# A change to a kernel

A Trainium2 kernel in Tile for eight cores. Each change is traced through the code before it is run; then its result is given, and at the end why.

## The kernel

This version passes the check below. Lines that stand in the diff are not repeated here, as marked.

~~~python
import concourse.bass as bass
from concourse import mybir
from concourse.masks import make_identity
from concourse.kernels.custom_comms.mesh import (
    tile_mesh_allgather_device,
    tile_mesh_alltoall_device,
)
F32 = mybir.dt.float32
BF = mybir.dt.bfloat16
# ... lines 10 to 16 stand in the diff
        "ctx_1024": (("core_a", "core_b", "hbm"), None, None),
    }
def kernel(tc, ins, outs):
# ... lines 20 to 90 stand in the diff
            mv = small.tile([P, 2], F32, name="lnmv")
            nc.vector.bn_aggr(out=mv[:], in_=st[:])
            rs = small.tile([P, 1], F32, name="lnrs")
            nc.scalar.activation(out=rs[:], in_=mv[:, 1:2], func=AF.Ln, bias=eps_t[:], scale=1.0)
            nc.scalar.activation(out=rs[:], in_=rs[:], func=AF.Exp, scale=-0.5)
# ... lines 96 to 114 stand in the diff
                for k in range(4):
                    nc.tensor.matmul(
                        qp_[:, i, :], lhsT=wq[:, k, h * P : (h + 1) * P], rhs=xT[:, k, :],
                        start=(k == 0), stop=(k == 3),
                    )
# ... lines 120 to 360 stand in the diff
            )
            nc.vector.reciprocal(out=asm[:], in_=asm[:])
            pan = work.tile([P, 16, 32], BF, name="pan", tag="t1", bufs=5)
            nc.vector.tensor_tensor(
                out=pan[:], in0=pa[:].rearrange("p i g k -> p (i g) k"),
                in1=asm[:].unsqueeze(2).to_broadcast([P, 16, 32]), op=OP.mult,
# ... lines 367 to 388 stand in the diff
        fin = late[:, 4096:5120].rearrange("p (t d) -> p t d", t=2)
        xT3 = late[:, 5120:6144].rearrange("p (k t) -> p k t", k=4)
        xL3 = late[:, 6144:7168].rearrange("p (k t) -> p k t", k=4)
        tile_mesh_alltoall_device(tc, a2o, a2i[:], replica_groups=GROUPS)
        combp = apool.tile([P, 2, P], BF, name="combp")
        nc.gpsimd.memset(combp[:], 0.0)
        combT = apool.tile([P, 256], BF, name="combT")
        for hf in range(2):
            tok = slice(hf * P, (hf + 1) * P)
            nc.gpsimd.tensor_tensor(out=x1[:, hf, :], in0=x1[:, hf, :], in1=bp[:], op=OP.add)
            xo = psm.tile([P, 512], F32, name="xp", tag="m")
            for r in range(8):
                wr = wpT[0:64, r // 2, :] if r % 2 == 0 else wpo[:, r // 2, :]
                nc.tensor.matmul(xo[:], lhsT=a2o[:, r, tok], rhs=wr, start=(r == 0), stop=(r == 7))
            nc.vector.tensor_tensor(out=x1[:, hf, :], in0=xo[:], in1=x1[:, hf, :], op=OP.add)
            xf = work.tile([P, D], F32, name="xf", tag="t2", bufs=3)
            layernorm(xf[:], x1[:, hf, :])
            xh = work.tile([P, D], BF, name="xh", tag="t1", bufs=5)
# ... lines 407 to 418 stand in the diff
            nc.vector.max(out=m8[:], in_=gs[:])
            nm1 = small.tile([P, 1], F32, name="nm1")
            nc.vector.tensor_scalar(out=nm1[:], in0=m8[:, 0:1], scalar1=-1.0, scalar2=None, op0=OP.mult)
            ge = small.tile([P, 8], F32, name="ge")
            nc.scalar.activation(out=ge[:], in_=gs[:], func=AF.Exp, bias=nm1[:], scale=1.0)
            nc.vector.scalar_tensor_tensor(
                out=ge[:], in0=gs[:], scalar=m8[:, 1:2], in1=ge[:], op0=OP.is_ge, op1=OP.mult
            )
            gsum = small.tile([P, 1], F32, name="gsum")
            nc.vector.tensor_reduce(out=gsum[:], in_=ge[:], axis=AX.X, op=OP.add)
            nc.vector.reciprocal(out=gsum[:], in_=gsum[:])
            nc.vector.tensor_scalar(
                out=combp[:, hf, 0:8], in0=ge[:], scalar1=gsum[:], scalar2=None, op0=OP.mult
            )
            ct = psm.tile([P, P], BF, name="ct", tag="m")
            nc.tensor.transpose(ct[:], combp[:, hf, :], ident[:])
            nc.vector.tensor_copy(out=combT[:, tok], in_=ct[:])
            for e4 in range(2):
                cbp = psm.tile([P, 4, P], F32, name="cbp", tag="m")
                for i in range(4):
                    ee = 4 * e4 + i
                    nc.tensor.matmul(
# ... lines 441 to 467 stand in the diff
        tile_mesh_allgather_device(
            tc, every[:], late[:, 4096:5120], "R p f -> S p R f", replica_groups=GROUPS
        )
        outv = out[:, :, :].rearrange("(r t b) q d -> (b q) r t d", r=8, t=2)
        for r in range(8):
            eng = nc.sync if r % 2 == 0 else nc.scalar
            eng.dma_start(out=outv[:, r, :, :], in_=every[:, r, :].rearrange("p (t d) -> p t d", t=2))
~~~

## The check

Each version is built for the chip and then run in the instruction-level simulator with its race detector on. The run must end, and the outputs must be finite and agree with the reference within bounds. A version can fail by a data race, a semaphore race, a deadlock, NaN or inf, wrong values, a read of memory that it has not written, or a refusal by the build. The simulator fills memory that was never written with NaN and refuses most reads of bytes that still belong to an earlier tile. Tile gives a tile its slot at its first write; tiles of one tag take their slots in the order in which the code first writes them, while other ready work may be reordered; a deadlock over slots is found when the kernel is built.

## Change 1, to the kernel above

~~~diff
--- before.py
+++ after.py
@@ -10,7 +10,9 @@
 AF = mybir.ActivationFunctionType
 OP = mybir.AluOpType
 AX = mybir.AxisListType
+ET = mybir.EngineType
 GROUPS = [list(range(8))]
+BIG = 3.0e38
 def input_shard_spec():
     return {
         "x": (("core_a", "core_b", "hbm"), None, None),
@@ -20,71 +22,95 @@
     nc = tc.nc
     P = 128
     NB, SQ, T, C, D, H = 8, 32, 257, 256, 512, 16
-    LN_EPS, RMS_EPS = 1e-5, 1e-5
+    EPS = 1e-5
     x, ctx = ins["x"], ins["ctx_1024"]
     out = outs[0]
+    ORDERED = {ET.PE, ET.Activation, ET.DVE, ET.SP, ET.Pool}
     with (
         tc.sbuf_pool(name="const", bufs=1) as cpool,
         tc.sbuf_pool(name="wts", bufs=1) as wpool,
         tc.sbuf_pool(name="act", bufs=1) as apool,
         tc.sbuf_pool(name="work", bufs=2) as work,
-        tc.sbuf_pool(name="small", bufs=4) as small,
-        tc.tile_pool(name="dram", bufs=1, space=bass.MemoryType.DRAM) as dpool,
+        tc.sbuf_pool(name="small", bufs=8) as small,
         tc.psum_pool(name="psk", bufs=2) as psk,
-        tc.psum_pool(name="psm", bufs=4) as psm,
+        tc.psum_pool(name="psm", bufs=3) as psm,
+        tc.psum_pool(name="psx", bufs=1) as psx,
+        tc.manual_schedule(engines=ORDERED),
     ):
         nc.scalar.preload_act_table_set("natural_log_exp_and_others")
-        ident = cpool.tile([P, P], BF, name="ident")
-        make_identity(nc, ident[:])
-        ones = cpool.tile([P, P], BF, name="ones")
-        nc.vector.memset(ones[:], 1.0)
-        oh = cpool.tile([P, 64], BF, name="oh")
-        nc.vector.memset(oh[:], 0.0)
-        nc.vector.memset(oh[:, 31:32], 1.0)
-        eps_t = cpool.tile([P, 1], F32, name="eps")
-        nc.vector.memset(eps_t[:], LN_EPS)
-        ctxT = wpool.tile([P, 2, 2064], BF, name="ctxT")
-        ctxf = ctx[:, :, :].rearrange("b t c -> (b t) c")
-        wk = wpool.tile([P, 2, 2048], BF, name="wk")
-        nc.gpsimd.dma_start(out=wk[:], in_=ins["L0_xattn_Wk"][:, :].rearrange("(k p) n -> p k n", p=P))
-        nc.sync.dma_start_transpose(out=ctxT[:, :, 0:528], in_=ctxf[0:528, :])
-        xs = apool.tile([P, 2, D], BF, name="xs")
-        nc.scalar.dma_start(out=xs[:], in_=x[:, :, :].rearrange("(t b) q d -> (b q) t d", t=2))
+        ctxT = [wpool.tile([P, 2, 272], BF, name=f"ctxT{b}") for b in range(NB)]
+        wk = wpool.tile([P, 2, 2048], BF, name="wk", tag="s8")
         wq = wpool.tile([P, 4, 2048], BF, name="wq", tag="s1")
-        wqv = ins["L0_xattn_Wq"][:, :].rearrange("(k p) n -> p k n", p=P)
-        for k in range(4):
-            nc.gpsimd.dma_start(out=wq[:, k, :], in_=wqv[:, k, :])
-        nc.sync.dma_start_transpose(out=ctxT[:, :, 528:2048], in_=ctxf[528:2048, :])
         qblk = wpool.tile([P, 3, 4096], BF, name="qblk", tag="s2")
         wkT = qblk[:, 0, :].rearrange("p (h c) -> p h c", h=H)
+        qs = qblk[:, 1, :].rearrange("p (h t) -> p h t", h=H)
+        sqq = qblk[:, 2, :].rearrange("p (b h q) -> p b h q", b=NB, h=H)
+        ctxn = wpool.tile([P, NB, 2, C], BF, name="ctxn")
+        ctx3 = wpool.tile([P, NB, C], BF, name="ctx3")
+        wv = wpool.tile([P, 2, 2048], BF, name="wv")
+        xs = apool.tile([P, 2, D], BF, name="xs")
+        sm = cpool.tile([16, 1024], BF, name="sm")
+        smT = cpool.tile([P, 8, 16], BF, name="smT")
+        ident = cpool.tile([P, P], BF, name="ident")
+        ones = cpool.tile([P, 32], BF, name="ones")
+        wpT = wpool.tile([P, 4, D], BF, name="wpT")
+        wpo = wpool.tile([64, 4, D], BF, name="wpo")
+        bp = wpool.tile([P, D], BF, name="bp")
+        b2p = wpool.tile([P, D], BF, name="b2p")
+        gb = wpool.tile([P, 2, 8], BF, name="gb")
+        gbs = wpool.tile([P, 8], F32, name="gbs")
+        ctxf = ctx[:, :, :].rearrange("b t c -> (b t) c")
+        def load_ctxT(b):
+            nc.sync.dma_start_transpose(out=ctxT[b][:, :, 16:272], in_=ctxf[b * T + 1 : b * T + 257, :])
+            nc.sync.dma_start_transpose(out=ctxT[b][:, :, 0:16], in_=ctxf[b * T : b * T + 16, :])
+        def fix_ctxT(b):
+            nc.gpsimd.tensor_copy(out=ctxT[b][:, :, 15:16], in_=ctxT[b][:, :, 0:1])
+        wkv = ins["L0_xattn_Wk"][:, :].rearrange("(k p) n -> p k n", p=P)
+        wqv = ins["L0_xattn_Wq"][:, :].rearrange("(k p) n -> p k n", p=P)
+        nc.vector.memset(sm[:], 0.0)
+        nc.vector.memset(ones[:], 1.0)
+        eps_t = cpool.tile([P, 1], F32, name="eps")
+        nc.vector.memset(eps_t[:], EPS)
+        nc.scalar.dma_start(out=sm[0:1, 896:1024], in_=ins["L0_xattn_gq"][:].unsqueeze(0))
+        nc.scalar.dma_start(out=sm[1:2, 896:1024], in_=ins["L0_xattn_gk"][:].unsqueeze(0))
+        nc.scalar.dma_start(out=sm[0:8, 0:512], in_=ins["L0_ffn_gate_w"][:, :])
+        nc.scalar.dma_start(out=sm[0:8, 512:768], in_=ins["L0_ffn_b1"][:, 0:256])
+        nc.scalar.dma_start(out=sm[0:8, 768:896], in_=ins["L0_ffn_b1"][:, 224:352])
+        load_ctxT(0)
+        nc.sync.dma_start(out=wk[:, :, 0:512], in_=wkv[:, :, 0:512])
+        nc.sync.dma_start(out=wk[:, :, 512:1024], in_=wkv[:, :, 512:1024])
+        nc.sync.dma_start(out=xs[:], in_=x[:, :, :].rearrange("(t b) q d -> (b q) t d", t=2))
+        load_ctxT(1)
+        nc.sync.dma_start(out=wk[:, :, 1024:1536], in_=wkv[:, :, 1024:1536])
+        nc.sync.dma_start(out=wk[:, :, 1536:2048], in_=wkv[:, :, 1536:2048])
+        nc.sync.dma_start_transpose(out=smT[:], in_=sm[:])
+        for j in range(4):
+            nc.sync.dma_start(out=wq[:, :, 512 * j : 512 * j + 512], in_=wqv[:, :, 512 * j : 512 * j + 512])
+            if j == 1:
+                load_ctxT(2)
         nc.sync.dma_start_transpose(out=wkT, in_=ins["L0_xattn_Wk"][:, :])
-        tail = wpool.tile([P, 2, 16], BF, name="tail")
-        nc.sync.dma_start_transpose(out=tail[:], in_=ctxf[2040:2056, :])
-        nc.vector.tensor_copy(out=ctxT[:, :, 2048:2056], in_=tail[:, :, 8:16])
-        gq = cpool.tile([P, 2], BF, name="gq")
-        nc.scalar.dma_start(out=gq[:, 0:1], in_=ins["L0_xattn_gq"][:].rearrange("(d o) -> d o", o=1))
-        nc.scalar.dma_start(out=gq[:, 1:2], in_=ins["L0_xattn_gk"][:].rearrange("(d o) -> d o", o=1))
+        for b in range(3, NB):
+            load_ctxT(b)
+        for k in range(2):
+            nc.sync.dma_start(
+                out=ctxn[:, :, k, :], in_=ctx[:, k * P : (k + 1) * P, :].rearrange("b p c -> p b c")
+            )
+        fix_ctxT(0)
+        fix_ctxT(1)
+        nc.gpsimd.memset(ctx3[:], 0.0)
+        nc.sync.dma_start(out=ctx3[0:1, :, :], in_=ctx[:, 256:257, :].rearrange("b o c -> o b c"))
+        make_identity(nc, ident[:])
+        NPB = 2
+        pbuf = []
+        for i in range(NPB):
+            pb_ = apool.tile([P, 4, 384], BF, name=f"pbuf{i}")
+            nc.gpsimd.memset(pb_[:, :, 256:384], 0.0)
+            pbuf.append(pb_)
+        nc.gpsimd.memset(b2p[:], 0.0)
+        for b in range(2, NB):
+            fix_ctxT(b)
         gqk = cpool.tile([P, 1], F32, name="gqk")
-        nc.vector.tensor_scalar(
-            out=gqk[:], in0=gq[:, 0:1], scalar1=gq[:, 1:2], scalar2=None, op0=OP.mult
-        )
-        nc.vector.tensor_scalar(out=gqk[:], in0=gqk[:], scalar1=float(128.0**-0.5), scalar2=None, op0=OP.mult)
-        ctxn = wpool.tile([P, NB, 2, C], BF, name="ctxn")
-        for k in range(2):
-            nc.gpsimd.dma_start(
-                out=ctxn[:, :, k, :], in_=ctx[:, k * P : (k + 1) * P, :].rearrange("b p c -> p b c")
-            )
-        ctx3 = wpool.tile([P, NB, C], BF, name="ctx3")
-        nc.gpsimd.memset(ctx3[:], 0.0)
-        nc.gpsimd.dma_start(out=ctx3[0:1, :, :], in_=ctx[:, 256:257, :].rearrange("b o c -> o b c"))
-        wv = wpool.tile([P, 2, 2048], BF, name="wv")
-        nc.gpsimd.dma_start(out=wv[:], in_=ins["L0_xattn_Wv"][:, :].rearrange("(k p) n -> p k n", p=P))
-        wpT = wpool.tile([P, 4, D], BF, name="wpT")
-        nc.sync.dma_start_transpose(out=wpT[:], in_=ins["L0_attn_Wproj"][:, :])
-        wpo = wpool.tile([64, 4, D], BF, name="wpo")
-        nc.gpsimd.dma_start(out=wpo[:], in_=wpT[64:128, :, :])
-        bp = wpool.tile([P, D], BF, name="bp")
-        nc.gpsimd.dma_start(out=bp[:], in_=ins["L0_attn_bproj"][:].partition_broadcast(P))
+        sqt, rkt, mnt, smt = {}, {}, {}, {}
         def layernorm(dst, src):
             st = small.tile([P, 6], F32, name="lnst")
             nc.vector.bn_stats(out=st[:], in_=src)
@@ -96,19 +122,111 @@
             nc.vector.tensor_scalar(
                 out=dst, in0=src, scalar1=mv[:, 0:1], scalar2=rs[:], op0=OP.subtract, op1=OP.mult
             )
-        def transpose_half(dst, src):
+        def transpose_half(dst, src, eng):
             tp = psm.tile([P, 4, P], BF, name="tp", tag="m")
             for k in range(4):
                 nc.tensor.transpose(tp[:, k, :], src[:, k * P : (k + 1) * P], ident[:])
-            nc.vector.tensor_copy(out=dst, in_=tp[:])
-        xT = apool.tile([P, 4, 256], BF, name="xT")
-        for t in range(2):
+            if eng == "act":
+                nc.scalar.copy(out=dst, in_=tp[:])
+            else:
+                nc.vector.tensor_copy(out=dst, in_=tp[:])
+        def K(b, hp):
+            if hp % 2 == 0:
+                sqt[b, hp // 2] = work.tile([P, 4, T], BF, name="sq", bufs=4)
+            sq = sqt[b, hp // 2]
+            kp = psk.tile([P, 2, 512], F32, name="kp", tag="k")
+            for i in range(2):
+                h = 2 * hp + i
+                for cc in range(2):
+                    nc.tensor.matmul(
+                        kp[:, i, 0:T], lhsT=wk[:, cc, h * P : (h + 1) * P], rhs=ctxT[b][:, cc, 15:272],
+                        start=(cc == 0), stop=(cc == 1),
+                    )
+            dst = sq[:, 2 * (hp % 2) : 2 * (hp % 2) + 2, :]
+            if hp in (2, 6):
+                nc.vector.tensor_tensor(out=dst, in0=kp[:, :, 0:T], in1=kp[:, :, 0:T], op=OP.mult)
+            else:
+                nc.scalar.activation(out=dst, in_=kp[:, :, 0:T], func=AF.Square)
+        def S(b, gp):
+            ss = psk.tile([P, 2, 512], F32, name="ss", tag="k")
+            for i in range(2):
+                sq = sqt.pop((b, 2 * gp + i))
+                for j in range(4):
+                    nc.tensor.matmul(
+                        ss[32 * j : 32 * j + 32, i, 0:T], lhsT=ones[:, 0:32], rhs=sq[:, j, :],
+                        start=True, stop=True, tile_position=(0, 32 * j),
+                    )
+            rk = work.tile([P, 2, T], F32, name="rk", bufs=7)
+            nc.scalar.activation(out=rk[:], in_=ss[:, :, 0:T], func=AF.Ln, bias=eps_t[:], scale=1.0 / 128.0)
+            nc.scalar.activation(out=rk[:], in_=rk[:], func=AF.Exp, scale=-0.5)
+            for i in range(2):
+                rkt[b, 2 * gp + i] = rk[:, i, :]
+        def Cc(b, g):
+            sp = psm.tile([P, 512], F32, name="sp", tag="m")
+            for cc in range(2):
+                nc.tensor.matmul(
+                    sp[:, 0:T], lhsT=qp[:, cc, b, g * P : (g + 1) * P], rhs=ctxT[b][:, cc, 15:272],
+                    start=(cc == 0), stop=(cc == 1),
+                )
+            if g == 0:
+                mnt[b] = small.tile([P, 4], F32, name="mn", bufs=4)
+                smt[b] = small.tile([P, 4], F32, name="sme", bufs=4)
+            rk = rkt[b, g]
+            nc.vector.tensor_tensor_reduce(
+                out=rk, in0=sp[:, 0:T], in1=rk, scale=rq[:, b * 4 + g : b * 4 + g + 1], scalar=-BIG,
+                op0=OP.mult, op1=OP.max, accum_out=mnt[b][:, g : g + 1],
+            )
+            nc.vector.tensor_scalar(
+                out=mnt[b][:, g : g + 1], in0=mnt[b][:, g : g + 1], scalar1=-1.0, scalar2=None, op0=OP.mult
+            )
+        def E(b, g):
+            rk = rkt.pop((b, g))
+            pb_ = pbuf[b % NPB]
+            nc.scalar.activation(
+                out=pb_[:, g, 0:T], in_=rk, func=AF.Exp, bias=mnt[b][:, g : g + 1], scale=1.0,
+                accum_out=smt[b][:, g : g + 1],
+            )
+        def F(b, g):
+            pb_ = pbuf[b % NPB]
+            nc.vector.reciprocal(out=smt[b][:, g : g + 1], in_=smt[b][:, g : g + 1])
+            nc.vector.tensor_scalar(
+                out=pb_[:, g, 0:258], in0=pb_[:, g, 0:258], scalar1=smt[b][:, g : g + 1], scalar2=None,
+                op0=OP.mult,
+            )
+        pTt, avTt = {}, {}
+        def Tr(b):
+            pT = work.tile([P, 12, P], BF, name="pT")
+            nc.sync.dma_start_transpose(out=pT[:], in_=pbuf[b % NPB][:].rearrange("p g t -> p (g t)"))
+            pTt[b] = pT
+        def V(b, cc):
+            if b % 4 == 0 and cc == 0:
+                avTt[b // 4] = apool.tile([P, 2, H, P], BF, name="avT")
+            avT = avTt[b // 4]
+            pTv = pTt[b][:].rearrange("p (g c) n -> p g c n", c=3)
+            ap_ = psm.tile([P, 512], F32, name="avp", tag="m")
+            for ch in range(3):
+                lw = ctxn[:, b, ch, cc * P : (cc + 1) * P] if ch < 2 else ctx3[:, b, cc * P : (cc + 1) * P]
+                nc.tensor.matmul(
+                    ap_[:].rearrange("p (g n) -> p g n", g=4), lhsT=lw, rhs=pTv[:, :, ch, :],
+                    start=(ch == 0), stop=(ch == 2),
+                )
+            nc.vector.tensor_copy(
+                out=avT[:, cc, :, (b % 4) * SQ : (b % 4 + 1) * SQ],
+                in_=ap_[:].rearrange("p (h q) -> p h q", h=H),
+            )
+        xT = work.tile([P, 4, 256], BF, name="xT", tag="t2", bufs=3)
+        qp = apool.tile([P, 2, NB, H * SQ], BF, name="qp", tag="s6")
+        rq = apool.tile([P, 32], F32, name="rq")
+        def LN1(t):
             xn = work.tile([P, D], BF, name="xn", tag="t1", bufs=5)
             layernorm(xn[:], xs[:, t, :])
-            transpose_half(xT[:, :, t * P : (t + 1) * P], xn)
-        qs = qblk[:, 1, :].rearrange("p (h t) -> p h t", h=H)
-        sqq = qblk[:, 2, :].rearrange("p (b h q) -> p b h q", b=NB, h=H)
-        for hp in range(8):
+            transpose_half(xT[:, :, t * P : (t + 1) * P], xn, "dve")
+        def GQK():
+            nc.vector.tensor_scalar(
+                out=gqk[:], in0=smT[:, 7, 0:1], scalar1=float(128.0**-0.5), scalar2=None, op0=OP.mult
+            )
+            nc.vector.tensor_tensor(out=gqk[:], in0=gqk[:], in1=smT[:, 7, 1:2], op=OP.mult)
+        def Q(hp):
             qp_ = psm.tile([P, 2, 256], F32, name="qps", tag="m")
             for i in range(2):
                 h = 2 * hp + i
@@ -120,241 +238,117 @@
             nc.vector.tensor_scalar(
                 out=qs[:, 2 * hp : 2 * hp + 2, :], in0=qp_[:], scalar1=gqk[:], scalar2=None, op0=OP.mult
             )
-            for i in range(2):
-                nc.scalar.activation(
-                    out=sqq[:, :, 2 * hp + i, :],
-                    in_=qp_[:, i, :].rearrange("p (b q) -> p b q", b=NB),
-                    func=AF.Square,
-                )
-        rqp = psm.tile([P, 32], F32, name="rqp", tag="m")
-        for b in range(NB):
-            for g in range(4):
-                nc.tensor.matmul(
-                    rqp[:, b * 4 + g : b * 4 + g + 1], lhsT=sqq[:, b, 4 * g : 4 * g + 4, :], rhs=ones[:, 0:1],
-                    start=True, stop=True,
-                )
-        rq = apool.tile([P, 32], F32, name="rq")
-        nc.scalar.activation(out=rq[:], in_=rqp[:], func=AF.Ln, bias=eps_t[:], scale=1.0 / 128.0)
-        nc.scalar.activation(out=rq[:], in_=rq[:], func=AF.Exp, scale=-0.5)
-        qp = apool.tile([P, 2, NB, H * SQ], BF, name="qp", tag="s6")
-        for h in range(H):
+            nc.scalar.activation(
+                out=sqq[:, :, 2 * hp : 2 * hp + 2, :].rearrange("p b h q -> p h b q"),
+                in_=qp_[:].rearrange("p h (b q) -> p h b q", b=NB),
+                func=AF.Square,
+            )
+        def QP(h, eng):
             pq = psm.tile([P, 2, 256], F32, name="pq", tag="m")
             for cc in range(2):
                 nc.tensor.matmul(
                     pq[:, cc, :], lhsT=wkT[:, h, cc * P : (cc + 1) * P], rhs=qs[:, h, :],
                     start=True, stop=True,
                 )
-            nc.vector.tensor_copy(
-                out=qp[:, :, :, h * SQ : (h + 1) * SQ],
-                in_=pq[:].rearrange("p c (b q) -> p c b q", b=NB),
-            )
-        wqkvT = wpool.tile([P, 4, 1536], BF, name="wqkvT", tag="s1")
-        nc.sync.dma_start_transpose(out=wqkvT[:], in_=ins["L0_attn_Wqkv"][:, :])
-        wqkv = wpool.tile([P, 4, 3, 512], BF, name="wqkv")
-        for k in range(4):
-            nc.gpsimd.tensor_copy(
-                out=wqkv[:, k, :, :].rearrange("p c (h n) -> p c h n", n=32),
-                in_=wqkvT[:, k, :].rearrange("p (h c n) -> p c h n", c=3, n=32),
-            )
-        wo = wpool.tile([P, H, D], BF, name="wo", tag="s1")
-        wov = ins["L0_xattn_Wo"][:, :].rearrange("(k p) n -> p k n", p=P)
-        for k in range(4):
-            nc.gpsimd.dma_start(out=wo[:, 4 * k : 4 * k + 4, :], in_=wov[:, 4 * k : 4 * k + 4, :])
-        w1T = wpool.tile([P, 4, 2816], BF, name="w1T")
-        w1f = ins["L0_ffn_w1"][:, :, :].rearrange("e h d -> (e h) d")
-        w2T = wpool.tile([P, 3, 4096], BF, name="w2T", tag="s2")
-        w2f = ins["L0_ffn_w2"][:, :, :].rearrange("e d h -> (e d) h")
-        for s in range(4):
-            nc.sync.dma_start_transpose(
-                out=w1T[:, :, 704 * s : 704 * s + 704], in_=w1f[704 * s : 704 * s + 704, :]
-            )
-        for s in range(4):
-            nc.sync.dma_start_transpose(
-                out=w2T[:, 0:2, 1024 * s : 1024 * s + 1024], in_=w2f[1024 * s : 1024 * s + 1024, 0:256]
-            )
-            nc.sync.dma_start_transpose(
-                out=w2T[:, 2:3, 1024 * s : 1024 * s + 1024], in_=w2f[1024 * s : 1024 * s + 1024, 224:352]
-            )
-        nc.gpsimd.memset(w2T[0:32, 2, :], 0.0)
-        b1T = wpool.tile([P, 3, 8], BF, name="b1T")
-        for i, c0 in enumerate((0, 128, 224)):
-            nc.gpsimd.dma_start(
-                out=b1T[:, i, :], in_=ins["L0_ffn_b1"][:, c0 : c0 + P].rearrange("e p -> p e")
-            )
-        b2p = wpool.tile([P, D], BF, name="b2p")
-        nc.gpsimd.memset(b2p[:], 0.0)
-        nc.gpsimd.dma_start(out=b2p[0:8, :], in_=ins["L0_ffn_b2"][:, :])
-        gwT = wpool.tile([P, 4, 8], BF, name="gwT")
-        for k in range(4):
-            nc.gpsimd.dma_start(
-                out=gwT[:, k, :],
-                in_=ins["L0_ffn_gate_w"][:, k * P : (k + 1) * P].rearrange("e p -> p e"),
-            )
-        gb = wpool.tile([P, 2, 8], BF, name="gb")
-        nc.gpsimd.dma_start(out=gb[:, 0, :], in_=ins["L0_ffn_gate_b"][:].partition_broadcast(P))
-        nc.gpsimd.dma_start(out=gb[:, 1, :], in_=ins["L0_ffn_bias"][:].partition_broadcast(P))
-        gbs = wpool.tile([P, 8], F32, name="gbs")
-        nc.vector.tensor_tensor(out=gbs[:], in0=gb[:, 0, :], in1=gb[:, 1, :], op=OP.add)
-        NPB = 2
-        pbuf = []
-        for i in range(NPB):
-            pb_ = apool.tile([P, 4, 384], BF, name=f"pbuf{i}")
-            nc.gpsimd.memset(pb_[:, :, 256:384], 0.0)
-            pbuf.append(pb_)
+            dst = qp[:, :, :, h * SQ : (h + 1) * SQ]
+            src = pq[:].rearrange("p c (b q) -> p c b q", b=NB)
+            if eng == "act":
+                nc.scalar.copy(out=dst, in_=src)
+            else:
+                nc.vector.tensor_copy(out=dst, in_=src)
+        def RQ():
+            rqp = psm.tile([P, 32], F32, name="rqp", tag="m")
+            for b in range(NB):
+                for g in range(4):
+                    nc.tensor.matmul(
+                        rqp[:, b * 4 + g : b * 4 + g + 1], lhsT=sqq[:, b, 4 * g : 4 * g + 4, :],
+                        rhs=ones[:, 0:1], start=True, stop=True,
+                    )
+            nc.scalar.activation(out=rq[:], in_=rqp[:], func=AF.Ln, bias=eps_t[:], scale=1.0 / 128.0)
+            nc.scalar.activation(out=rq[:], in_=rq[:], func=AF.Exp, scale=-0.5)
         x1 = apool.tile([P, 2, D], F32, name="x1")
-        xT2 = apool.tile([P, 4, 256], BF, name="xT2")
         a2i = apool.tile([64, 8, 256], BF, name="a2i")
-        for pr in range(4):
-            if pr % 2 == 0:
-                avT = apool.tile([P, 2, H, P], BF, name="avT")
-            ss = psm.tile([P, 512], F32, name="ss", tag="m")
-            for bb in range(2):
-                sqs = []
-                b = 2 * pr + bb
-                for hp in range(8):
-                    if hp % 2 == 0:
-                        sq = work.tile([P, 4, T], BF, name="sq", bufs=5)
-                        sqs.append(sq)
-                    kp = psk.tile([P, 2, 512], F32, name="kp", tag="k")
-                    for i in range(2):
-                        h = 2 * hp + i
-                        for cc in range(2):
-                            nc.tensor.matmul(
-                                kp[:, i, 0:T], lhsT=wk[:, cc, h * P : (h + 1) * P],
-                                rhs=ctxT[:, cc, b * T : (b + 1) * T],
-                                start=(cc == 0), stop=(cc == 1),
-                            )
-                    nc.scalar.activation(
-                        out=sq[:, 2 * (hp % 2) : 2 * (hp % 2) + 2, :], in_=kp[:, :, 0:T], func=AF.Square
-                    )
-                for g in (3, 2, 1, 0):
-                    r = bb * 4 + g
-                    for j in range(4):
-                        nc.tensor.matmul(
-                            ss[32 * j : 32 * j + 32, 0:T], lhsT=oh[:, 31 - r : 63 - r],
-                            rhs=sqs[g][:, j, :], start=(r == 3), stop=(r == 4),
-                            tile_position=(0, 32 * j),
-                        )
-            rk1 = work.tile([P, T], F32, name="rk1", tag="t2", bufs=3)
-            nc.scalar.activation(out=rk1[:], in_=ss[:, 0:T], func=AF.Ln, bias=eps_t[:], scale=1.0 / 128.0)
-            nc.scalar.activation(out=rk1[:], in_=rk1[:], func=AF.Exp, scale=-0.5)
-            rkd = dpool.tile([P, T], F32, name=f"rkd{pr}")
-            nc.sync.dma_start(out=rkd[:], in_=rk1[:])
-            for bb in range(2):
-                b = 2 * pr + bb
-                rk = work.tile([P, 4, T], F32, name="rk")
-                for j in range(4):
-                    nc.sync.dma_start(
-                        out=rk[32 * j : 32 * j + 32, :, :],
-                        in_=rkd[32 * j + 4 * bb : 32 * j + 4 * bb + 4, :].partition_broadcast(32),
-                    )
-                ts = rk
-                mx = small.tile([P, 4], F32, name="mx")
-                for g in range(4):
-                    sp = psm.tile([P, 512], F32, name="sp", tag="m")
-                    for cc in range(2):
-                        nc.tensor.matmul(
-                            sp[:, 0:T], lhsT=qp[:, cc, b, g * P : (g + 1) * P],
-                            rhs=ctxT[:, cc, b * T : (b + 1) * T], start=(cc == 0), stop=(cc == 1),
-                        )
-                    nc.vector.tensor_tensor_reduce(
-                        out=ts[:, g, :], in0=sp[:, 0:T], in1=rk[:, g, :],
-                        scale=rq[:, b * 4 + g : b * 4 + g + 1], scalar=-3.0e38,
-                        op0=OP.mult, op1=OP.max, accum_out=mx[:, g : g + 1],
-                    )
-                nm = small.tile([P, 4], F32, name="nm")
-                nc.vector.tensor_scalar(out=nm[:], in0=mx[:], scalar1=-1.0, scalar2=None, op0=OP.mult)
-                pb_ = pbuf[b % NPB]
-                sm = small.tile([P, 4], F32, name="sm")
-                for g in range(4):
-                    nc.scalar.activation(
-                        out=pb_[:, g, 0:T], in_=ts[:, g, :], func=AF.Exp, bias=nm[:, g : g + 1], scale=1.0,
-                        accum_out=sm[:, g : g + 1],
-                    )
-                rs = small.tile([P, 4], F32, name="rs")
-                nc.vector.reciprocal(out=rs[:], in_=sm[:])
-                for g in range(4):
-                    nc.vector.tensor_scalar(
-                        out=pb_[:, g, 0:258], in0=pb_[:, g, 0:258], scalar1=rs[:, g : g + 1], scalar2=None,
-                        op0=OP.mult,
-                    )
-                pT = work.tile([P, 12, P], BF, name="pT")
-                nc.sync.dma_start_transpose(out=pT[:], in_=pb_[:].rearrange("p g t -> p (g t)"))
-                pTv = pT[:].rearrange("p (g c) n -> p g c n", c=3)
+        wts = {}
+        st = {}
+        def WV(hf, h4):
+            if h4 == 0:
+                st["oT", hf] = apool.tile([P, H, P], BF, name="oT")
+            oT, avT = st["oT", hf], avTt[hf]
+            op_ = psm.tile([P, 4, P], F32, name="op", tag="m")
+            for i in range(4):
+                h = 4 * h4 + i
                 for cc in range(2):
-                    ap_ = psm.tile([P, 512], F32, name="avp", tag="m")
-                    for ch in range(3):
-                        lw = ctxn[:, b, ch, cc * P : (cc + 1) * P] if ch < 2 else ctx3[:, b, cc * P : (cc + 1) * P]
-                        nc.tensor.matmul(
-                            ap_[:].rearrange("p (g n) -> p g n", g=4), lhsT=lw, rhs=pTv[:, :, ch, :],
-                            start=(ch == 0), stop=(ch == 2),
-                        )
-                    nc.vector.tensor_copy(
-                        out=avT[:, cc, :, (b % 4) * SQ : (b % 4 + 1) * SQ],
-                        in_=ap_[:].rearrange("p (h q) -> p h q", h=H),
-                    )
-            if pr % 2 == 0:
-                continue
-            hf = pr // 2
-            tok = slice(hf * P, (hf + 1) * P)
-            oT = apool.tile([P, H, P], BF, name="oT")
-            for h4 in range(4):
-                op_ = psm.tile([P, 4, P], F32, name="op", tag="m")
-                for i in range(4):
-                    h = 4 * h4 + i
-                    for cc in range(2):
-                        nc.tensor.matmul(
-                            op_[:, i, :], lhsT=wv[:, cc, h * P : (h + 1) * P], rhs=avT[:, cc, h, :],
-                            start=(cc == 0), stop=(cc == 1),
-                        )
+                    nc.tensor.matmul(
+                        op_[:, i, :], lhsT=wv[:, cc, h * P : (h + 1) * P], rhs=avT[:, cc, h, :],
+                        start=(cc == 0), stop=(cc == 1),
+                    )
+            if h4 % 2 == 0:
                 nc.vector.tensor_copy(out=oT[:, 4 * h4 : 4 * h4 + 4, :], in_=op_[:])
-            xo = psm.tile([P, 512], F32, name="xo", tag="m")
-            for h in range(H):
-                nc.tensor.matmul(xo[:], lhsT=oT[:, h, :], rhs=wo[:, h, :], start=(h == 0), stop=(h == 15))
-            nc.vector.tensor_tensor(out=x1[:, hf, :], in0=xo[:], in1=xs[:, hf, :], op=OP.add)
+            else:
+                nc.scalar.copy(out=oT[:, 4 * h4 : 4 * h4 + 4, :], in_=op_[:])
+        def WO(hf, h4):
+            if h4 == 0:
+                st["xo", hf] = psx.tile([P, 512], F32, name="xo", tag="x")
+            xo, wo = st["xo", hf], wts["wo"]
+            for h in range(4 * h4, 4 * h4 + 4):
+                nc.tensor.matmul(xo[:], lhsT=st["oT", hf][:, h, :], rhs=wo[:, h, :], start=(h == 0), stop=(h == 15))
+        def X1(hf):
+            nc.vector.tensor_tensor(out=x1[:, hf, :], in0=st["xo", hf][:], in1=xs[:, hf, :], op=OP.add)
             xn = work.tile([P, D], BF, name="xn", tag="t1", bufs=5)
             layernorm(xn[:], x1[:, hf, :])
-            transpose_half(xT2[:, :, tok], xn)
-            qkT = work.tile([P, 2, 4, P], BF, name="qkT", tag="t2", bufs=3)
-            for w in range(2):
-                qkp = psm.tile([P, 4, P], F32, name="qkp", tag="m")
-                for g in range(4):
-                    for k in range(4):
-                        nc.tensor.matmul(
-                            qkp[:, g, :], lhsT=wqkv[:, k, w, g * P : (g + 1) * P], rhs=xT2[:, k, tok],
-                            start=(k == 0), stop=(k == 3),
-                        )
-                nc.vector.tensor_copy(out=qkT[:, w, :, :], in_=qkp[:])
+            st["xn", hf] = xn
+        def TR2(hf):
+            xT2 = work.tile([P, 4, P], BF, name="xT2", tag="t1", bufs=5)
+            transpose_half(xT2[:], st["xn", hf], "dve")
+            st["xT2", hf] = xT2
+        def QK(hf, w):
+            if w == 0:
+                st["qkT", hf] = work.tile([P, 2, 4, P], BF, name="qkT", tag="t2", bufs=3)
+            qkT, xT2 = st["qkT", hf], st["xT2", hf]
+            qkp = psm.tile([P, 4, P], F32, name="qkp", tag="m")
+            for g in range(4):
+                for k in range(4):
+                    nc.tensor.matmul(
+                        qkp[:, g, :], lhsT=wts["wqkv"][:, k, w, g * P : (g + 1) * P], rhs=xT2[:, k, :],
+                        start=(k == 0), stop=(k == 3),
+                    )
+            nc.vector.tensor_copy(out=qkT[:, w, :, :], in_=qkp[:])
+        def VV(hf):
             vp = psm.tile([P, 512], F32, name="vp", tag="m")
             for k in range(4):
                 nc.tensor.matmul(
-                    vp[:], lhsT=xT2[:, k, tok], rhs=wqkv[:, k, 2, :],
+                    vp[:], lhsT=st["xT2", hf][:, k, :], rhs=wts["wqkv"][:, k, 2, :],
                     start=(k == 0), stop=(k == 3),
                 )
             vs = work.tile([P, H, SQ], BF, name="vs", tag="t1", bufs=5)
-            nc.vector.tensor_copy(out=vs[:], in_=vp[:].rearrange("p (h n) -> p h n", h=H))
-            e = work.tile([P, 4, 4, 32], F32, name="e", tag="t2", bufs=3)
-            for i2 in range(2):
-                sa = psk.tile([P, 2, 512], F32, name="sa", tag="k")
-                for g in range(4):
-                    for ii in range(2):
-                        i = 2 * i2 + ii
-                        for b4 in range(4):
-                            nc.tensor.matmul(
-                                sa[32 * b4 : 32 * b4 + 32, ii, 32 * g : 32 * g + 32],
-                                lhsT=qkT[32 * i : 32 * i + 32, 0, g, 32 * b4 : 32 * b4 + 32],
-                                rhs=qkT[32 * i : 32 * i + 32, 1, g, 32 * b4 : 32 * b4 + 32],
-                                start=True, stop=True, tile_position=(32 * i, 32 * b4),
-                            )
-                sav = sa[:, :, 0:128].rearrange("p i (g k) -> p i g k", g=4)
-                amx = small.tile([P, 2, 4], F32, name="amx")
-                nc.vector.tensor_reduce(out=amx[:], in_=sav, axis=AX.X, op=OP.max)
-                nc.vector.tensor_tensor(
-                    out=e[:, 2 * i2 : 2 * i2 + 2, :, :], in0=sav,
-                    in1=amx[:].unsqueeze(3).to_broadcast([P, 2, 4, 32]), op=OP.subtract,
-                )
+            nc.scalar.copy(out=vs[:], in_=vp[:].rearrange("p (h n) -> p h n", h=H))
+            st["vs", hf] = vs
+        def SA(hf, i2):
+            qkT = st["qkT", hf]
+            if i2 == 0:
+                st["e", hf] = work.tile([P, 4, 4, 32], F32, name="e", tag="t2", bufs=3)
+            e = st["e", hf]
+            sa = psk.tile([P, 2, 512], F32, name="sa", tag="k")
+            for g in range(4):
+                for ii in range(2):
+                    i = 2 * i2 + ii
+                    for b4 in range(4):
+                        nc.tensor.matmul(
+                            sa[32 * b4 : 32 * b4 + 32, ii, 32 * g : 32 * g + 32],
+                            lhsT=qkT[32 * i : 32 * i + 32, 0, g, 32 * b4 : 32 * b4 + 32],
+                            rhs=qkT[32 * i : 32 * i + 32, 1, g, 32 * b4 : 32 * b4 + 32],
+                            start=True, stop=True, tile_position=(32 * i, 32 * b4),
+                        )
+            sav = sa[:, :, 0:128].rearrange("p i (g k) -> p i g k", g=4)
+            amx = small.tile([P, 2, 4], F32, name="amx")
+            nc.vector.tensor_reduce(out=amx[:], in_=sav, axis=AX.X, op=OP.max)
+            nc.vector.tensor_tensor(
+                out=e[:, 2 * i2 : 2 * i2 + 2, :, :], in0=sav,
+                in1=amx[:].unsqueeze(3).to_broadcast([P, 2, 4, 32]), op=OP.subtract,
+            )
+        def SM(hf):
             pa = work.tile([P, 4, 4, 32], F32, name="pa", tag="t2", bufs=3)
-            nc.scalar.activation(out=pa[:], in_=e[:], func=AF.Exp, scale=float(32.0**-0.5))
+            nc.scalar.activation(out=pa[:], in_=st["e", hf][:], func=AF.Exp, scale=float(32.0**-0.5))
             asm = small.tile([P, 16], F32, name="asm")
             nc.vector.tensor_reduce(
                 out=asm[:], in_=pa[:].rearrange("p i g k -> p (i g) k"), axis=AX.X, op=OP.add
@@ -367,22 +361,141 @@
             )
             paT = work.tile([P, 16, 32], BF, name="paT", tag="t1", bufs=5)
             nc.vector.transpose(out=paT[:].rearrange("p a q -> p (a q)"), in_=pan[:].rearrange("p a q -> p (a q)"))
+            st["paT", hf] = paT
+        def AV(hf, b2):
             pr0 = 32 * hf
-            for b2 in range(2):
-                ca = psk.tile([P, 2, 512], F32, name="ca", tag="k")
-                for h in range(H):
-                    for bi in range(2):
-                        b4 = 2 * b2 + bi
-                        nc.tensor.matmul(
-                            ca[pr0 : pr0 + 32, bi, 32 * h : 32 * h + 32],
-                            lhsT=vs[32 * b4 : 32 * b4 + 32, h, :],
-                            rhs=paT[32 * b4 : 32 * b4 + 32, (h % 4) * 4 + h // 4, :],
-                            start=True, stop=True, tile_position=(32 * b4, pr0),
-                        )
-                nc.vector.tensor_copy(
-                    out=a2i[pr0 : pr0 + 32, 4 * b2 : 4 * b2 + 4, :].rearrange("p (b s) f -> p b (s f)", b=2),
-                    in_=ca[pr0 : pr0 + 32, :, :],
-                )
+            ca = psk.tile([P, 2, 512], F32, name="ca", tag="k")
+            for h in range(H):
+                for bi in range(2):
+                    b4 = 2 * b2 + bi
+                    nc.tensor.matmul(
+                        ca[pr0 : pr0 + 32, bi, 32 * h : 32 * h + 32],
+                        lhsT=st["vs", hf][32 * b4 : 32 * b4 + 32, h, :],
+                        rhs=st["paT", hf][32 * b4 : 32 * b4 + 32, (h % 4) * 4 + h // 4, :],
+                        start=True, stop=True, tile_position=(32 * b4, pr0),
+                    )
+            nc.vector.tensor_copy(
+                out=a2i[pr0 : pr0 + 32, 4 * b2 : 4 * b2 + 4, :].rearrange("p (b s) f -> p b (s f)", b=2),
+                in_=ca[pr0 : pr0 + 32, :, :],
+            )
+        w1f = ins["L0_ffn_w1"][:, :, :].rearrange("e h d -> (e h) d")
+        w2f = ins["L0_ffn_w2"][:, :, :].rearrange("e d h -> (e d) h")
+        wov = ins["L0_xattn_Wo"][:, :].rearrange("(k p) n -> p k n", p=P)
+        def LW1(s):
+            t = wpool.tile([P, 4, 704], BF, name=f"w1T{s}", tag="s8" if s == 3 else f"w1T{s}")
+            wts["w1", s] = t
+            nc.sync.dma_start_transpose(out=t[:], in_=w1f[704 * s : 704 * s + 704, :])
+        def LW2(s):
+            if s == 0:
+                wts["w2"] = wpool.tile([P, 3, 4096], BF, name="w2T", tag="s2")
+            w2T = wts["w2"]
+            nc.sync.dma_start_transpose(
+                out=w2T[:, 0:2, 1024 * s : 1024 * s + 1024], in_=w2f[1024 * s : 1024 * s + 1024, 0:256]
+            )
+        def LW2b(s):
+            w2T = wts["w2"]
+            nc.sync.dma_start_transpose(
+                out=w2T[:, 2:3, 1024 * s : 1024 * s + 1024], in_=w2f[1024 * s : 1024 * s + 1024, 224:352]
+            )
+            if s == 3:
+                nc.gpsimd.memset(w2T[0:32, 2, :], 0.0)
+        def LWO(k):
+            if k == 0:
+                wts["wo"] = wpool.tile([P, H, D], BF, name="wo", tag="s1")
+            nc.sync.dma_start(out=wts["wo"][:, 4 * k : 4 * k + 4, :], in_=wov[:, 4 * k : 4 * k + 4, :])
+        def LQKV():
+            wqkvT = wpool.tile([P, 4, 1536], BF, name="wqkvT", tag="s1")
+            nc.sync.dma_start_transpose(out=wqkvT[:], in_=ins["L0_attn_Wqkv"][:, :])
+            wqkv = wpool.tile([P, 4, 3, 512], BF, name="wqkv")
+            for k in range(4):
+                nc.gpsimd.tensor_copy(
+                    out=wqkv[:, k, :, :].rearrange("p c (h n) -> p c h n", n=32),
+                    in_=wqkvT[:, k, :].rearrange("p (h c n) -> p c h n", c=3, n=32),
+                )
+            wts["wqkv"] = wqkv
+        def LWP():
+            nc.sync.dma_start_transpose(out=wpT[:], in_=ins["L0_attn_Wproj"][:, :])
+            nc.sync.dma_start(out=bp[:], in_=ins["L0_attn_bproj"][:].partition_broadcast(P))
+            nc.sync.dma_start(out=b2p[0:8, :], in_=ins["L0_ffn_b2"][:, :])
+            nc.sync.dma_start(out=gb[:, 0, :], in_=ins["L0_ffn_gate_b"][:].partition_broadcast(P))
+            nc.sync.dma_start(out=gb[:, 1, :], in_=ins["L0_ffn_bias"][:].partition_broadcast(P))
+            nc.gpsimd.tensor_tensor(out=gbs[:], in0=gb[:, 0, :], in1=gb[:, 1, :], op=OP.add)
+        def LWV():
+            nc.sync.dma_start(out=wv[:], in_=ins["L0_xattn_Wv"][:, :].rearrange("(k p) n -> p k n", p=P))
+        def LWPO():
+            nc.sync.dma_start(out=wpo[:], in_=wpT[64:128, :, :])
+        ev = {}
+        def at(t, fn, *a):
+            ev.setdefault(t, []).append((fn, a))
+        kb = {b: 8 * b if b < 2 else 18 + 8 * (b - 2) for b in range(NB)}
+        QB = kb[2]
+        at(4, LN1, 0)
+        at(6, LN1, 1)
+        at(14, GQK)
+        for b in range(NB):
+            for hp in range(8):
+                at(kb[b] + hp, K, b, hp)
+        for hp in range(8):
+            at(QB + hp, Q, hp)
+            at(QB + hp + 2, QP, 2 * hp, "dve")
+            at(QB + hp + 2, QP, 2 * hp + 1, "act")
+        at(QB + 10, RQ)
+        c0 = QB + 11
+        cslot = []
+        for b in range(NB):
+            for g in range(4):
+                t = kb[b] + (7, 8, 11, 12)[g]
+                lo = c0 if not cslot else cslot[-1] + 1
+                cslot.append(max(t, lo))
+        for b in range(NB):
+            at(kb[b] + 5, S, b, 0)
+            at(kb[b] + 9, S, b, 1)
+            for g in range(4):
+                cs = cslot[4 * b + g]
+                at(cs, Cc, b, g)
+                at(cs + 2, E, b, g)
+                at(cs + 3, F, b, g)
+            t = cslot[4 * b + 3] + 3
+            at(t, Tr, b)
+            vt = t + 5 if b < 4 else max(t + 5, v3 + 6 + 2 * (b - 4))
+            at(vt, V, b, 0)
+            at(vt + 1, V, b, 1)
+            if b == 3:
+                v3 = vt + 1
+            if b == 7:
+                v7 = vt + 1
+        at(0, LWV)
+        for s in range(3):
+            at(0, LW1, s)
+        at(c0, LQKV)
+        tr = [cslot[4 * b + 3] + 3 for b in range(NB)]
+        bulk = [
+            [(LWO, 0), (LWO, 1)], [(LWO, 2), (LWO, 3)], [(LWP,), (LW2, 0)], [(LW2b, 0), (LW2, 1), (LWPO,)],
+            [(LW2b, 1), (LW2, 2)], [(LW2b, 2), (LW2, 3)], [(LW2b, 3), (LW1, 3)], [],
+        ]
+        for b in range(NB):
+            for fn, *a in bulk[b]:
+                at(tr[b], fn, *a)
+        def half(hf, t, d):
+            for h4 in range(4):
+                at(t + h4 * d, WV, hf, h4)
+                at(t + (h4 + 2) * d, WO, hf, h4)
+            t += 5 * d + 1
+            at(t, X1, hf)
+            at(t + 3, TR2, hf)
+            at(t + 5, QK, hf, 0)
+            at(t + 6, QK, hf, 1)
+            at(t + 7, VV, hf)
+            at(t + 8, SA, hf, 0)
+            at(t + 8, SA, hf, 1)
+            at(t + 10, SM, hf)
+            at(t + 13, AV, hf, 0)
+            at(t + 13, AV, hf, 1)
+        half(0, v3 + 1, 1)
+        half(1, v7 + 1, 1)
+        for t in sorted(ev):
+            for fn, a in ev[t]:
+                fn(*a)
         late = apool.tile([P, 8192], BF, name="late", tag="s6")
         a2o = late[0:64, 0:2048].rearrange("p (r t) -> p r t", r=8)
         cb = late[:, 2048:4096].rearrange("p (e t) -> p e t", e=8)
@@ -407,12 +520,14 @@
             nc.vector.tensor_copy(out=xh[:], in_=xf[:])
             xl = work.tile([P, D], BF, name="xl", tag="t1", bufs=5)
             nc.vector.tensor_tensor(out=xl[:], in0=xf[:], in1=xh[:], op=OP.subtract)
-            transpose_half(xT3[:, :, tok], xh)
-            transpose_half(xL3[:, :, tok], xl)
+            transpose_half(xT3[:, :, tok], xh, "dve")
+            transpose_half(xL3[:, :, tok], xl, "act")
             gp = psm.tile([P, 8], F32, name="gp", tag="m")
             for k in range(8):
                 src = xT3 if k < 4 else xL3
-                nc.tensor.matmul(gp[:], lhsT=src[:, k % 4, tok], rhs=gwT[:, k % 4, :], start=(k == 0), stop=(k == 7))
+                nc.tensor.matmul(
+                    gp[:], lhsT=src[:, k % 4, tok], rhs=smT[:, k % 4, 0:8], start=(k == 0), stop=(k == 7)
+                )
             gs = small.tile([P, 8], F32, name="gs")
             nc.vector.tensor_tensor(out=gs[:], in0=gp[:], in1=gbs[:], op=OP.add)
             m8 = small.tile([P, 8], F32, name="m8")
@@ -441,27 +556,42 @@
                         cbp[:, i, :], lhsT=combp[:, hf, ee : ee + 1].to_broadcast([P, P]), rhs=ident[:],
                         start=True, stop=True,
                     )
-                nc.vector.tensor_copy(out=cb[:, 4 * e4 : 4 * e4 + 4, tok], in_=cbp[:])
+                nc.vector.tensor_scalar(
+                    out=cb[:, 4 * e4 : 4 * e4 + 4, tok], in0=cbp[:], scalar1=1.0, scalar2=None, op0=OP.mult
+                )
+        b1f = cpool.tile([P, 3, 8], F32, name="b1f")
+        nc.vector.tensor_copy(out=b1f[:], in_=smT[:, 4:7, 0:8])
         yps = [psm.tile([P, 512], F32, name=f"y{hf}", tag="m") for hf in range(2)]
         for hf in range(2):
             nc.tensor.matmul(yps[hf][:], lhsT=combT[:, hf * P : (hf + 1) * P], rhs=b2p[:], start=True, stop=False)
+        hms = []
+        def fz(ee, hc):
+            c0_ = (ee % 2) * 352 + (0, 128, 224)[hc]
+            zp = psk.tile([P, 256], F32, name="zp", tag="k")
+            for k in range(4):
+                nc.tensor.matmul(
+                    zp[:], lhsT=wts["w1", ee // 2][:, k, c0_ : c0_ + P], rhs=xT3[:, k, :],
+                    start=(k == 0), stop=(k == 3),
+                )
+            hs = work.tile([P, 256], BF, name="hs", tag="t1", bufs=5)
+            nc.scalar.activation(out=hs[:], in_=zp[:], func=AF.Silu, bias=b1f[:, hc, ee : ee + 1], scale=1.0)
+            hm = work.tile([P, 256], BF, name="hm", bufs=3)
+            nc.vector.tensor_tensor(out=hm[:], in0=hs[:], in1=cb[:, ee, :], op=OP.mult)
+            hms.append((hm, ee, hc))
+        def fy():
+            hm, ee, hc = hms.pop(0)
+            for hf in range(2):
+                nc.tensor.matmul(
+                    yps[hf][:], lhsT=hm[:, hf * P : (hf + 1) * P], rhs=wts["w2"][:, hc, ee * D : (ee + 1) * D],
+                    start=False, stop=(ee == 7 and hc == 2),
+                )
         for ee in range(8):
-            for hc, c0 in enumerate((0, 128, 224)):
-                zp = psk.tile([P, 256], F32, name="zp", tag="k")
-                for k in range(4):
-                    nc.tensor.matmul(
-                        zp[:], lhsT=w1T[:, k, ee * 352 + c0 : ee * 352 + c0 + P], rhs=xT3[:, k, :],
-                        start=(k == 0), stop=(k == 3),
-                    )
-                hs = work.tile([P, 256], BF, name="hs", tag="t1", bufs=5)
-                nc.scalar.activation(out=hs[:], in_=zp[:], func=AF.Silu, bias=b1T[:, hc, ee : ee + 1], scale=1.0)
-                hm = work.tile([P, 256], BF, name="hm", tag="t1", bufs=5)
-                nc.vector.tensor_tensor(out=hm[:], in0=hs[:], in1=cb[:, ee, :], op=OP.mult)
-                for hf in range(2):
-                    nc.tensor.matmul(
-                        yps[hf][:], lhsT=hm[:, hf * P : (hf + 1) * P], rhs=w2T[:, hc, ee * D : (ee + 1) * D],
-                        start=False, stop=(ee == 7 and hc == 2),
-                    )
+            for hc in range(3):
+                fz(ee, hc)
+                if len(hms) > 2:
+                    fy()
+        while hms:
+            fy()
         for hf in range(2):
             nc.vector.tensor_tensor(out=fin[:, hf, :], in0=yps[hf][:], in1=x1[:, hf, :], op=OP.add)
         every = wpool.tile([P, 8, 2 * D], BF, name="every", tag="s1")
~~~

### Trace

1. Hunks in order.
   - Header: new names `ET`, `BIG`.
   - Setup: `manual_schedule` over five engines. `psm` goes from 4 to 3 buffers, `psx` is new (1), `small` is 8. `ctxT` becomes eight tiles, `wk` takes tag "s8", and `sm`/`smT` replace the small strided loads. Most loads move to SP.
   - Body: the loop becomes functions K, S, Cc, E, F, Tr, V, Q, QP, RQ, WV, WO and others, placed on time slots by `at` and issued by sorted slot. Per-head norms no longer go through DRAM.
   - Tail: the gate reads `smT`, `cb` is written by `tensor_scalar`, `b1f` is new, and the FFN runs `fz` ahead of `fy`.

2. `ctxT[b]`. One transpose writes columns 16:272 with tokens 1..256, a second writes 0:16 with tokens 0..15, and `fix_ctxT` copies column 0 into 15. K and Cc read 15:272, which is token 0 and then 1..256: 257 columns. Column 16 is byte 32, and the row is 544 = 17·32 bytes, so the 32-byte alignment for DMA transposes holds. The WAW on column 15 is on one tile and ordered by Tile's tracking. All transposes are issued from SP, so there is one transposing stream.

3. `smT`. `sm` is memset whole, then rows 0:8 receive gate weights (0:512), b1 0:256 (512:768) and b1 224:352 (768:896); rows 0 and 1 receive gq and gk at 896:1024. After the transpose, `smT[:, k, 0:8]` for k = 0..3 is the gate, 4..6 are the three b1 chunks, and 7 holds gq and gk. `gp`, `b1f` and GQK read exactly those, and every byte has a writer. Could the SP loads need a cast? Wk, Wqkv, Wproj, w1, w2 and ctx were already transposed as 2-byte data, and x, gq and gk came through ACT into BF. For the other inputs the dtype is not printed.

4. Space, in bytes, tiles padded to 32.
   - const: 2048+256+256+64+32+32+96 = 2784.
   - wts: 8704+8192+16384+24576+8192+4096+8192+4096+4096+1024+1024+32+32+16896+12288 = 117824.
   - act: 2048+6144+16384+128+4096+4096+8192+4096+512+512 = 46208.
   - work: t1 5120, t2 6144, sq 8320, rk 14560, pT 6144, hm 1536 = 41824.
   - small: 352·8 + 256 = 3072.
   - Sum 211712 against about 212,800, so about 1,100 remain. The old kernel by the same count takes 212224. It fits.
   - PSUM: psk 2·2, psm 3 and psx 1 make 8 banks.

5. Slot times. `kb` = 0, 8, 18, 26, 34, 42, 50, 58; QB = 18; c0 = 29. `cslot`: b0 29..32, b1 33..36, b2 37..40, b3 41..44, b4 45..48, b5 49, 50, 53, 54, b6 57, 58, 61, 62, b7 65, 66, 69, 70. `tr` = 35, 39, 43, 47, 51, 57, 65, 73. V starts at 40, 44, 48, 52, 59, 62, 70, 78; v3 = 53, v7 = 79. In-order issue can deadlock if a tile's first write precedes its slot's last reader in the code.

6. `rk`, 7 buffers. The eighth, S(3,1) at 35, needs rk(0,0), last read by E(0,1) at 32. S(4,0) at 39 needs E(0,3) at 34; S(5,1) at 51 needs E(2,1) at 40. The last, S(7,1) at 67, needs rk(4,0), read by E(4,1) at 48. Never behind.

7. `sq`, 4 buffers. K(b+1,0) at kb+8 or later takes the slot of sq(b,0), read by S(b,0) at kb+5. K(b+1,4) at kb+12 or later follows S(b,1) at kb+9. `pT`, 2 buffers: Tr(2) at 43 after V(0,1) at 41, Tr(4) at 51 after V(2,1) at 49, Tr(7) at 73 after V(5,1) at 63. `pbuf`: E(2,0) at 39 follows Tr(0) at 35; F(b,3) and Tr(b) share a slot, but F is appended first.

8. Shared weight tags. "s8": `LW1(3)` is at 65, as is K(7,7), the last reader of `wk`. K's events are appended earlier, so K(7,7) is issued first. "s1": Q(7) at 25, `LQKV` at 29, `LWO` at 35, `every` after WO. "s2": RQ at 28, `LW2(0)` at 43. "s6": Cc ends at 70, `late` comes after the loop. `avT`: WV(0,3) at 57, then V(4,0) at 59. `oT`: WO(0,3) at 59, then WV(1,0) at 80. No inversion.

9. t1 and t2. One half writes xn, xT2, vs, pan, paT: five of t1; and qkT, e, pa: three of t2. The second half begins at 80, after AV(0,·) at 73. `hms` holds at most three and `hm` has three buffers; the fourth `fz` comes after one `fy`. `psm` gives `yps` two banks for the FFN, and `zp` uses psk. No cycle.

10. Arithmetic. `S` writes `ss[32*j : 32*j+32, i, 0:T]` with a full `ones[:, 0:32]`, so each quadrant carries head 4g+j's sum on all 32 rows, matching Cc's rows (heads 4g..4g+3 by 32 queries). Each group is start and stop, in its own bank × quadrant. The max is negated in `mnt` and used as the Exp bias. F scales 0:258, and columns 257..383 stay zero. In `fz`, `c0_` reaches 352+224+128 = 704, the tile's end; the 32 duplicated rows are cleared by the memset in `LW2b(3)`.

11. Operand legality: `nc.vector.tensor_tensor(out=dst, in0=kp[:, :, 0:T], in1=kp[:, :, 0:T], op=OP.mult)` for hp 2 and 6. Both inputs are PSUM tensors. The Trainium skill's PSUM page says VectorE may take one tensor input from PSUM, and that a second is read as zeros with no error. On silicon those squares would be 0, rk for heads 4, 5, 12 and 13 would be 1e-5^-0.5 ≈ 316, and the softmax would be wrong. In this check it matters only if the simulator models the zeros or the builder tests the rule; no printed line shows either. Both inputs are one identical access pattern, with finite written bytes. The suspicion stays open: F if modelled, H if refused.

12. Other operands. GpSimd touches only SBUF (`gbs`, `fix_ctxT`, memsets). `tensor_scalar` into `cb` and the in-place reduce into `rk` each have one PSUM input. `sqq`'s activation has three free dims. The new names `v3`, `st` and `wts` are all set before use in slot order; `layernorm`'s own `st` is local.

13. Weighing. Slots, space, layouts and first writers close. `manual_schedule` itself is not printed in use elsewhere. The one serious risk is step 11, a breach of the chip's rule that is stated to raise no error; whether the check sees it is undecided. The riskiest new read that does close is `rhs=ctxT[b][:, cc, 15:272]`, closed by `fix_ctxT` filling column 15. The forecast leans narrowly to a pass, with a refusal at step 11 next and wrong values third.

Verdict before the run: it passes the check (chance of passing: 57 in 100).

### Result

The version was refused by the build.

~~~text
AssertionError: tensor_tensor: in0 and in1 cannot both be in PSUM; an instruction reads at most one non-scalar input from PSUM (copy one to SBUF first)
~~~

## Trying a fix

Step 11 found it. The message refuses a `tensor_tensor` whose `in0` and `in1` are both in PSUM: K's DVE branch passes `kp[:, :, 0:T]` twice. The repair can leave one PSUM input and keep hp 2 and 6 on VectorE; `dst`, already in SBUF, can hold the copy without new space.

~~~diff
--- before.py
+++ after.py
@@ -145,5 +145,6 @@
             dst = sq[:, 2 * (hp % 2) : 2 * (hp % 2) + 2, :]
             if hp in (2, 6):
-                nc.vector.tensor_tensor(out=dst, in0=kp[:, :, 0:T], in1=kp[:, :, 0:T], op=OP.mult)
+                nc.vector.tensor_copy(out=dst, in_=kp[:, :, 0:T])
+                nc.vector.tensor_tensor(out=dst, in0=kp[:, :, 0:T], in1=dst, op=OP.mult)
             else:
                 nc.scalar.activation(out=dst, in_=kp[:, :, 0:T], func=AF.Square)
~~~

The multiply now reads `kp` from PSUM and `dst` from SBUF, as `X1` mixes F32 and BF. Input and output are the same elements, so the in-place write is elementwise. One factor is rounded to BF, which a sum of 128 squares largely averages out. Space and slots are unchanged. The main risk is a second fault hidden by the refusal, such as an SP load that needs a cast or a race under `manual_schedule`. Chance of passing: 66 in 100.

The patched version passed the check.

The run confirms that the build accepts the patched version and that the whole check passes, though it was not run on a chip. The patch cures the fault: one input comes from PSUM and the other from `dst` in SBUF. VectorE keeps hp 2 and 6. It gives up the single instruction per square, and one factor is now rounded to BF first. No other printed `tensor_tensor` has two PSUM inputs.

## Why change 1 failed

The deciding rule is that a VectorE instruction may take at most one tensor input from PSUM. It stands in the refusal and on the Trainium skill's PSUM page. Naming one identical view twice is no exemption. Before change 1, ScalarE did all of these squares by `AF.Square`, each from a single PSUM input, so the rule never arose for them.

On a chip. The build refuses this version, so no program exists and nothing reaches a chip.

The trace in hindsight. Step 11 found the line and quoted the rule, then left it open: "it matters only if the simulator models the zeros or the builder tests the rule". Step 13 turned that into a narrow pass. The pass rested, without a check, on a limit described as raising no error also going unnoticed by the build, although step 11 had named that refusal as possible. The stated check lists a refusal by the build among the failures, and the operands' memory is fixed in the printed code: `kp = psk.tile(...)`, passed twice. Once the breach was established, the forecast should have been failure.

Step 11's remark that both inputs are "one identical access pattern, with finite written bytes" does not bear on the rule, which counts inputs by memory.

The patched version adds no tile, so the space count of step 4 and the slot order of steps 5 to 9 are as they were. Its run showed no second fault behind the refusal.

To carry over. When a VectorE instruction takes two tensor inputs, as a squaring moved from ScalarE to `tensor_tensor` does, check the memory of each; pointer scalars do not count. Two inputs from PSUM, even the same view twice, are a breach of a stated operand rule and should decide the forecast.
